# A change to a kernel

A Trainium2 kernel in raw Bass. Each change is traced through the code before it is run; then its result is given, and at the end why.

## The inputs

The reference program's inputs, by name, type and shape:

~~~text
x: float32 [16, 128, 160, 160]
L0_conv_proj_w: float32 [64, 128]
L0_conv_dw1_w3: float32 [64, 1, 3, 3]
L0_conv_dw1_b3: float32 [64]
L0_conv_dw1_w5: float32 [64, 1, 5, 5]
L0_conv_dw1_b5: float32 [64]
L0_conv_dw2_w7: float32 [64, 1, 7, 7]
L0_conv_dw2_b7: float32 [64]
L0_conv_dw2_w9: float32 [64, 1, 9, 9]
L0_conv_dw2_b9: float32 [64]
L0_conv_dw2_w11: float32 [64, 1, 11, 11]
L0_conv_dw2_b11: float32 [64]
L0_conv_att1_w: float32 [2, 64]
L0_conv_att1_b: float32 [2]
L0_conv_att2_w: float32 [3, 64]
L0_conv_att2_b: float32 [3]
L0_conv_sp_w: float32 [2, 2, 7, 7]
L0_conv_sp_b: float32 [2]
~~~

## The kernel

This version passes the check below. Parts that the changes do not touch are left out, as marked.

~~~python
from contextlib import ExitStack
import concourse.bass as bass
from concourse import mybir
ALU = mybir.AluOpType
ACT = mybir.ActivationFunctionType
AX = mybir.AxisListType
F32 = mybir.dt.float32
BF16 = mybir.dt.bfloat16
I32 = mybir.dt.int32
H = W = 160
PIX = H * W
C, C2 = 128, 64
K1 = (3, 5)
K2 = (7, 9, 11)
DIL = 3
Q1 = 4
RIN1, ROUT1 = 32, 28
NB1 = 6
T1 = W // Q1
TO1 = T1 + 1
N1 = NB1 * TO1
J1 = 11
WB1 = 8 * RIN1
NPH = DIL
RPH = 54
PO2 = 82
N2 = NPH * PO2
# ... lines 28 to 34 stand in the diff
NG = C2 // G
HROWS = NB1 * ROUT1
CHS = HROWS * W
CHUNK = 800
SUB = CHUNK // 2
FILLS = [(0, 7), (7, 14), (14, 20), (20, 27), (27, 34), (34, 40)]
NF = len(FILLS)
MAP_STEPS = 2 + 2 * C2
ROUTE_STEPS = 30
NEG = -3.4028235e38
SPB = 40
def conv_block(nc, x, proj_w, w1, b1, w2, b2, att1_w, att1_b, att2_w, att2_b, sp_w, sp_b, out):
    B = x.shape[0]
    ctx = ExitStack()
    with ctx:
        def sb(name, shape, dt=F32):
            return ctx.enter_context(nc.sbuf_tensor(name, shape, dt))
        def sem(name):
            return ctx.enter_context(nc.semaphore(name))
        def dram(name, shape, dt=F32):
            return nc.dram_tensor(name, shape, dt).ap()
        pad1_d = dram("pad1_d", (2 * C2 * J1, 64))
        pad2_d = dram("pad2_d", (3 * C2 * J2, 128))
        padsp_d = dram("padsp_d", (28, 128))
        band1_d = dram("band1_d", (RIN1, 2, C2, J1 * 32))
        band2_d = dram("band2_d", (64, 3, C2, J2 * 64))
        bandsp_d = dram("bandsp_d", (48, 28, 64))
        bias_d = dram("bias_d", (5, C2))
        att_d = dram("att_d", (B, C, CHS))
        map_d = dram("map_d", (B, 4, 168, W))
        gate_d = dram("gate_d", (B, 3, PIX), BF16)
        xs = sb("xs", [128, 2, RIN1, W])
# ... lines 67 to 73 stand in the diff
        dx = sb("dx", [128, 2, CHUNK])
        da = sb("da", [128, 2, CHUNK])
        gmix = sb("gmix", [128, 1920], BF16)
        gt = gmix[0:3, 0:2 * CHUNK].rearrange("p (a n) -> p a n", a=2)
        gparts = gmix[64:64 + SPB, :].rearrange("p (a n) -> p a n", a=3)
        ones3 = sb("ones3", [3, 128], BF16)
        wsp = sb("wsp", [128, 7, 128])
        acc1 = sb("acc1", [128, 2, N1])
        acc2 = sb("acc2", [128, 2, N2])
        mina = sb("mina", [128, 4, W + 6])
        work = sb("work", [128, (NB1 + NPH) * W])
        nat1 = work[:, 0:NB1 * W]
        nat2 = work[:, NB1 * W:(NB1 + NPH) * W]
        minb = work[:, 0:4 * W].rearrange("p (b w) -> p b w", b=4)
        sg = work[64:64 + SPB, 0:2 * 640].rearrange("p (o n) -> p o n", o=2)
        wnat = sb("wnat", [C2, 285])
        spw = sb("spw", [1, 196])
        projt = sb("projt", [C, C2])
        a1t = sb("a1t", [C2, 2])
        a2t = sb("a2t", [C2, 3])
        b1n = sb("b1n", [C2, 2])
        attb = sb("attb", [1, 5])
# ... lines 96 to 102 stand in the diff
        swin = sb("swin", [C2, 5, 5])
        wmul = sb("wmul", [C2, 25 + 9])
        pooled = sb("pooled", [C2, 3])
        lg = sb("lg", [1, 32])
        idx = sb("idx", [1, 2], I32)
        psP = [ctx.enter_context(nc.psum_tensor(f"psP{i}", [128, 512], F32)) for i in range(2)]
        ps1 = [ctx.enter_context(nc.psum_tensor(f"psConv1_{i}", [128, 512], F32)) for i in range(2)]
        ps2 = [ctx.enter_context(nc.psum_tensor(f"psConv2_{i}", [128, 512], F32)) for i in range(2)]
        psG = [ctx.enter_context(nc.psum_tensor(f"psGate{i}", [128, 512], F32)) for i in range(2)]
        xpf = xp[:, :, :, :].rearrange("p c b t -> p (c b t)")
        pad1 = xpf[0:C2, 0:2 * J1 * 64].rearrange("p (v j z) -> p v j z", v=2, j=J1)
        o2 = 2 * J1 * 64
        pad2 = xpf[0:C2, o2:o2 + 3 * J2 * 128].rearrange("p (v j z) -> p v j z", v=3, j=J2)
        o3 = o2 + 3 * J2 * 128
        padsp = xpf[0:1, o3:o3 + 28 * 128].rearrange("p (r z) -> p r z", z=128)
        oS = o3 + 28 * 128
        waits_met = sem("waits_met")
        s_wnat = sem("s_wnat")
        s_padzero = sem("s_padzero")
        s_pad = sem("s_pad")
        s_pad_d = sem("s_pad_d")
        s_band = sem("s_band")
        s_init = sem("s_init")
        s_wsp = sem("s_wsp")
# ... lines 127 to 133 stand in the diff
        stats_ready = sem("stats_ready")
        stats_mm = sem("stats_mm")
        route_steps = sem("route_steps")
        pool_ready = sem("pool_ready")
        logits_mm = sem("logits_mm")
# ... lines 139 to 146 stand in the diff
        conv2_mm = sem("conv2_mm")
        conv2_evac = sem("conv2_evac")
        acc2_steps = sem("acc2_steps")
        att1_stored = [sem(f"att1_stored{i}") for i in range(2)]
        att2_stored = [sem(f"att2_stored{i}") for i in range(2)]
        nat_ready = sem("nat_ready")
        maps_stored = sem("maps_stored")
        min_loaded = sem("min_loaded")
        min_steps = sem("min_steps")
# ... lines 156 to 164 left out
        def wait(eng, s, value):
            if isinstance(value, int) and value <= 0:
                return
            eng.wait_ge(s, value)
        def wait_alone(eng, s, value):
            if isinstance(value, int) and value <= 0:
                return
            eng.wait_ge(s, value)
            eng.sem_inc(waits_met)
        def repeat(eng, lo, hi, body, written=0):
            for i in range(lo, min(lo + written, hi)):
                body(i)
            if lo + written < hi:
                with eng.Fori(lo + written, hi) as i:
                    body(i)
# ... lines 180 to 187 left out
        def neg_step(ap, count):
            return bass.AP(ap.tensor, ap.offset, [list(ap.ap[0]), [-1, count]])
        block = ctx.enter_context(nc.Block())
        @block.sync
        def _(sp):
            with nc.allow_non_contiguous_dma(reason="small weights, once"):
# ... lines 194 to 198 left out
                sp.dma_start(spw[:, :], bass.AP(sp_w.tensor, sp_w.offset, [[196, 1], [1, 196]])).then_inc(s_wnat, 16)
                sp.dma_start(projt[:, :], proj_w.rearrange("o c -> c o")).then_inc(s_wnat, 16)
                sp.dma_start(a1t[:, :], att1_w.rearrange("o c -> c o")).then_inc(s_wnat, 16)
                sp.dma_start(a2t[:, :], att2_w.rearrange("o c -> c o")).then_inc(s_wnat, 16)
                for v in range(2):
                    sp.dma_start(b1n[:, v:v + 1], bass.AP(b1[v].tensor, 0, [[1, C2], [1, 1]])).then_inc(s_wnat, 16)
                sp.dma_start(attb[:, 0:2], bass.AP(att1_b.tensor, 0, [[2, 1], [1, 2]])).then_inc(s_wnat, 16)
                sp.dma_start(attb[:, 2:5], bass.AP(att2_b.tensor, 0, [[3, 1], [1, 3]])).then_inc(s_wnat, 16)
                sp.dma_start(spbt[:, :], bass.AP(sp_b.tensor, 0, [[0, 128], [1, 2]])).then_inc(s_wnat, 16)
                for v, b in enumerate((*b1, *b2)):
                    sp.dma_start(bias_d[v:v + 1, :], bass.AP(b.tensor, 0, [[C2, 1], [1, C2]])).then_inc(s_wnat, 16)
# ... lines 210 to 216 stand in the diff
            def load_w1(s, g, v1, q):
                wait(sp, conv1_mm, s * 32 + 2 * g - 2)
# ... lines 219 to 239 stand in the diff
                px = bass.ds((2 * g + cp) * CHUNK, CHUNK)
                xf = x[sd].rearrange("c h w -> c (h w)")
                sp.dma_start(dx[:, cp, :], xf[:, px]).then_inc(d_loaded[cp], 16)
                sp.dma_start(da[:, cp, :], att_d[sd, :, px]).then_inc(d_loaded[cp], 16)
                sp.dma_start(gt[:, cp, :], gate_d[sd, :, px]).then_inc(d_loaded[cp], 16)
            for b in range(2):
                load_x(0, b)
            sp.wait_ge(s_pad_d, 48)
            def expand(band, pad, rows, n, width):
                sp.dma_start(bass.AP(band.tensor, 0, [[width, n], [n * width, rows], [1, width]]),
                             bass.AP(pad.tensor, width - 1, [[2 * width, n], [-1, rows], [1, width]])).then_inc(s_band, 16)
            expand(band1_d, pad1_d, RIN1, 2 * C2 * J1, 32)
# ... lines 252 to 257 left out
            expand(band2_d, pad2_d, 64, 3 * C2 * J2, 64)
            for b in range(2, NB1):
                load_x(0, b)
            sp.wait_ge(s_band, 48)
            def sample(s, first, last):
                wait_alone(sp, idx_ready, s + 1)
                v1 = sp.value_load(idx[0:1, 0:1], min_val=0, max_val=1)
                v2 = sp.value_load(idx[0:1, 1:2], min_val=0, max_val=2)
                wait_alone(sp, conv1_evac, 32 * s)
                wait_alone(sp, acc1_steps, MAP_STEPS * s)
                wait_alone(sp, conv2_evac, 32 * s)
                wait_alone(sp, acc2_steps, MAP_STEPS * s)
                if first:
                    sp.wait_ge(s_wnat, 16 * 19)
                sp.dma_start(bias1[:, :], bias_d[bass.ds(v1, 1), :].partition_broadcast(128)
                             if False else bass.AP(bias_d.tensor, v1 * C2, [[0, 128], [1, C2]])).then_inc(bias_loaded, 16)
# ... lines 274 to 294 stand in the diff
                repeat(sp, 3, 5, groups)
# ... lines 296 to 312 stand in the diff
                sp.wait_ge(att2_stored[q], 512 * B)
            sp.wait_ge(gate_stored, 48 * B)
            def last_chunks(g):
                for cp in range(2):
                    load_chunk(B - 1, g, cp)
            repeat(sp, 0, NG, last_chunks)
        @block.gpsimd
        def _(pool):
            nc.gpsimd.memset(xpf[0:C2, 0:oS], 0.0).then_inc(s_padzero, 1)
            nc.gpsimd.memset(xs[:, 0, 0:2, :], 0.0).then_inc(x_zeroed, 1)
            nc.gpsimd.memset(st1[0:4 * B, 0, :], 0.0)
            nc.gpsimd.memset(wsp[:, :, :], 0.0)
            nc.gpsimd.memset(mina[:, :, :], 0.0)
            nc.gpsimd.memset(ones3[:, :], 1.0)
            nc.gpsimd.memset(ph[:, :, :, :, :], 0.0).then_inc(s_init, 1)
            pool.wait_ge(s_init, 1)
            md = map_d.rearrange("b m h w -> (b m) (h w)")
            pool.dma_start(md[:, 0:3 * W], st1[0:4 * B, 0, 0:3 * W]).then_inc(s_mapzero, 16)
            pool.dma_start(md[:, 163 * W:168 * W], st1[0:4 * B, 0, 0:5 * W]).then_inc(s_mapzero, 16)
# ... lines 332 to 353 stand in the diff
                of = out[sd].rearrange("c h w -> c (h w)")
                pool.dma_start(of[:, bass.ds((2 * g + cp) * CHUNK, CHUNK)], dx[:, cp, :]).then_inc(out_stored[cp], 16)
            def sample(s, first, last):
                def groups(h):
                    for q in range(2):
                        for cp in range(2):
                            store_chunk(s - 1, 2 * h + q, cp)
                if not first:
                    repeat(pool, 0, 3, groups, peel(s))
                if not last:
                    zero_rows(s + 1, 0)
# ... lines 365 to 374 stand in the diff
                    store_chunk(s - 1, 15, 0)
                    store_chunk(s - 1, 15, 1)
                pool.wait_ge(nat_ready, s + 1)
                if first:
                    pool.wait_ge(s_mapzero, 32)
                for m in range(2):
                    v = nat1[32 * m:32 * m + 28, :].rearrange("p (b w) -> p b w", w=W)
                    d = map_d[s, m, 3:3 + 140, :].rearrange("(b i) w -> i b w", i=ROUT1)
                    pool.dma_start(d, v[:, 0:5, :]).then_inc(maps_stored, 16)
                    pool.dma_start(map_d[s, m, 143:163, :], v[0:20, 5, :]).then_inc(maps_stored, 16)
                    v = nat2[64 * m:64 * m + RPH, :].rearrange("p (r w) -> p r w", w=W)
                    d = map_d[s, 2 + m, 3:3 + 159, :].rearrange("(i r) w -> i r w", r=NPH)
# ... lines 387 to 390 left out
                wait(pool, sp_mm, 2 * s)
                for m in range(2):
                    for k, t in enumerate((mina[:, :, 3:3 + W], minb)):
                        src = bass.AP(map_d.tensor, s * (4 * 168 * W) + (2 * k + m) * 168 * W,
                                      [[W, 48], [SPB * W, 4], [1, W]])
                        pool.dma_start(t[64 * m:64 * m + 48, :, :], src).then_inc(min_loaded, 16)
                pool.wait_ge(gate_steps, 6 * (s + 1))
                for k in range(3):
                    d = gate_d[s, k, :].rearrange("(b i w) -> i b w", i=SPB, w=W)
                    pool.dma_start(d, gparts[:, k, :].rearrange("p (b w) -> p b w", w=W)).then_inc(gate_stored, 16)
# ... lines 401 to 404 left out
            repeat(pool, 0, NG, last_chunks)
            for cp in range(2):
                pool.wait_ge(out_stored[cp], 16 * NG * B)
# ... lines 408 to 410 left out
        def _(act):
            act.wait_ge(s_pad, 3)
            act.dma_start(pad1_d.rearrange("(v c j) z -> c v (j z)", v=2, c=C2),
                          pad1.rearrange("p v j z -> p v (j z)")).then_inc(s_pad_d, 16)
            act.dma_start(padsp_d.rearrange("(a r) z -> a r z", a=1), padsp).then_inc(s_pad_d, 16)
            act.dma_start(pad2_d.rearrange("(v c j) z -> c v (j z)", v=3, c=C2),
                          pad2.rearrange("p v j z -> p v (j z)")).then_inc(s_pad_d, 16)
            act.wait_ge(s_pad_d, 48)
            def evac_proj(s, b2):
                for bb in range(2):
                    b = 2 * b2 + bb
                    for k, (t0, t1) in enumerate(FILLS):
                        n = (s * NB1 + b) * NF + k
                        act.wait_ge(proj_mm, n + 1)
                        dst = xp[:, :, b, t0:t1].rearrange("p c t -> p t c")
                        src = psP[k % 2][:, 0:64 * (t1 - t0)].rearrange("p (t c) -> p t c", c=C2)
                        nc.scalar.activation(dst, src, ACT.Identity).then_inc(proj_evac, 1)
            def evac_conv1(s, g, h, q):
                wait(act, att1_stored[q], 64 * (s * 8 + h))
                for pr in range(2):
                    P = s * 32 + 2 * g + pr
                    act.wait_ge(conv1_mm, P + 1)
                    for ch in range(2):
                        cc = 2 * pr + ch
                        ps = ps1[pr][:, ch * N1:(ch + 1) * N1].rearrange("p (b t) -> p b t", t=TO1)
                        dst = st1[32 * cc:32 * cc + ROUT1, q, :].rearrange("p (b t k) -> p b t k", b=NB1, k=Q1)
                        for k in range(Q1):
                            t0 = 1 if k < 2 else 0
                            ins = nc.scalar.activation(dst[:, :, :, (k + 2) % 4], ps[32 * k:32 * k + ROUT1, :, t0:t0 + T1],
                                                       ACT.Identity, bias=bias1[32 * k:32 * k + ROUT1, bass.ds(g * G + cc, 1)])
                    ins.then_inc(conv1_evac, 1)
                act.wait_ge(conv1_evac, s * 32 + 2 * g + 2)
                for cc in range(G):
# ... lines 444 to 454 stand in the diff
                        for k in range(2):
                            p0 = 2 if k == 0 else 0
# ... lines 457 to 474 stand in the diff
                        evac_conv2(s, 2 * h + q, h, q)
                repeat(act, 0, 7, groups, peel(s))
                if not last:
# ... lines 478 to 484 stand in the diff
                        wait(act, gate_steps, 6 * s)
                    for o in range(2):
                        ins = nc.scalar.activation(sg[:, o, 320 * hf:320 * hf + 320], psP[hf][64 * o:64 * o + SPB, 0:320],
                                                   ACT.Sigmoid, bias=spbt[64 * o:64 * o + SPB, o:o + 1])
                    ins.then_inc(sig_done, 1)
            samples(act, sample)
            for q in range(2):
                act.wait_ge(att1_stored[q], 512 * B)
                act.wait_ge(att2_stored[q], 512 * B)
        @block.tensor
        def _(pe):
            pe.wait_ge(s_wnat, 16 * 19)
            def project(s, b2):
                for bb in range(2):
                    b = 2 * b2 + bb
                    for k, (t0, t1) in enumerate(FILLS):
                        n = (s * NB1 + b) * NF + k
                        if k % 3 == 0:
                            pe.wait_ge(xr_ready, 2 * (s * NB1 + b) + k // 3 + 1)
                        wait(pe, proj_evac, n - 1)
                        for t in range(t0, t1):
                            lhsT = xr[:, Q1 * t:Q1 * t + Q1, :].rearrange("p q i -> p (q i)")
                            ins = nc.tensor.matmul(psP[k % 2][:, 64 * (t - t0):64 * (t - t0) + 64], lhsT, projt[:, :],
                                                   start=True, stop=True)
                        ins.then_inc(proj_mm, 1)
            def project_all(s):
                repeat(pe, 0, 3, lambda b2: project(s, b2), 1 if isinstance(s, int) and s == 0 else 0)
            def route(s):
                pe.wait_ge(stats_ready, s + 1)
                pe.wait_ge(proj_evac, NB1 * NF * (s + 1))
                nc.tensor.matmul(psP[0][0:C2, 0:25], projt[:, :], stats[:, :, :].rearrange("p r c -> p (r c)"),
                                 start=True, stop=True).then_inc(stats_mm, 1)
                wait_alone(pe, pool_ready, s + 1)
                for n, (o, m, rhs) in enumerate(((32, 2, a1t), (40, 3, a2t), (48, 3, a2t))):
                    ins = nc.tensor.matmul(psP[0][0:1, o:o + m], pooled[:, n:n + 1], rhs[:, :], start=True, stop=True)
                ins.then_inc(logits_mm, 1)
            def conv1(s, g, h, q):
                pe.wait_ge(w1_loaded[q], 64 * (s * 8 + h + 1))
                for pr in range(2):
                    wait(pe, acc1_steps, s * MAP_STEPS + 2 + 4 * (2 * g + pr - 1))
                    for ch in range(2):
                        cc = 2 * pr + ch
                        o = ps1[pr][:, ch * N1:(ch + 1) * N1].rearrange("p (b t) -> p b t", t=TO1)
                        rhs = xp[:, bass.ds(g * G + cc, 1), :, :].rearrange("p c b t -> p (c b) t")
                        nc.tensor.matmul(o[:, :, 0:T1], w1t[:, q, cc, 0:128], rhs, start=True, stop=False, skip_group_check=True)
                        ins = nc.tensor.matmul(o[:, :, 1:1 + T1], w1t[:, q, cc, 128:256], rhs, start=False, stop=True,
                                               skip_group_check=True)
# ... lines 532 to 550 stand in the diff
                wait(pe, d_done, 2 * ci)
                for sub in range(2):
                    nc.tensor.matmul(psG[sub][:, 0:SUB], ones3[:, :], gt[:, cp, sub * SUB:(sub + 1) * SUB],
                                     start=True, stop=True).then_inc(d_bc, 1)
            project_all(0)
            route(0)
            def sample(s, first, last):
                if first:
                    pe.wait_ge(s_init, 1)
# ... lines 560 to 562 left out
                def groups(h):
                    for q in range(2):
                        g = 2 * h + q
                        conv1(s, g + 2, h + 1, q)
                        if not first:
                            broadcast(s - 1, g, 0)
                        conv2(s, g, h, q, 0)
                        if not first:
                            broadcast(s - 1, g, 1)
                        conv2(s, g, h, q, 1)
                repeat(pe, 0, 7, groups, peel(s))
                if not last:
                    wait_alone(pe, sig_done, 2 * s)
                    project_all(s + 1)
                for q in range(2):
                    g = 14 + q
                    if not first:
                        broadcast(s - 1, g, 0)
                    conv2(s, g, 7, q, 0)
                    if not first:
                        broadcast(s - 1, g, 1)
                    conv2(s, g, 7, q, 1)
                if not last:
                    route(s + 1)
                    pe.wait_ge(idx_ready, s + 2)
                else:
                    wait(pe, sig_done, 2 * s)
                pe.wait_ge(min_steps, 3 * (s + 1))
                for hf in range(2):
                    for kw in range(7):
                        ins = nc.tensor.matmul(psP[hf][0:104, 0:320], wsp[0:112, kw, 0:104], mina[0:112, 2 * hf:2 * hf + 2, kw:kw + W],
                                               start=(kw == 0), stop=(kw == 6))
                    ins.then_inc(sp_mm, 1)
# ... lines 596 to 599 left out
            repeat(pe, 0, NG, last_chunks)
        @block.vector
        def _(dve):
# ... lines 603 to 605 left out
            for dst, ks, kmax, z0, jn in ((pad1, K1, 5, 31, 7), (pad2, K2, 11, 68, 11)):
                for v, k in enumerate(ks):
                    e = (kmax - k) // 2
                    for kh in range(k):
                        src = wnat[:, o + kh * k + k - 1:o + kh * k + k]
                        ins = nc.vector.tensor_copy(dst[:, v, jn - e - (k - 1):jn - e + 1, z0 - e - kh], neg_step(src, k))
                    o += k * k
                ins.then_inc(s_pad, 1)
            for kh in range(7):
                for i in range(2):
                    ins = nc.vector.tensor_copy(
# ... lines 617 to 638 stand in the diff
                    n[0] += 1
                    ins.then_inc(route_steps, 1)
                    dve.wait_ge(route_steps, s * ROUTE_STEPS + n[0])
                dve.wait_ge(stats_mm, s + 1)
                step(nc.vector.tensor_copy(psx[:, :, :].rearrange("p r c -> p (r c)"), psP[0][0:C2, 0:25]))
                for dst, src, ax in ((srow, psx, 0), (swin, srow, 1)):
                    def line(t, k):
                        return t[:, k, :] if ax == 0 else t[:, :, k]
                    step(nc.vector.tensor_copy(line(dst, 2), line(src, 0)))
                    step(nc.vector.tensor_tensor(line(dst, 1), line(src, 0), line(src, 4), ALU.subtract))
                    step(nc.vector.tensor_tensor(line(dst, 0), line(dst, 1), line(src, 3), ALU.subtract))
                    step(nc.vector.tensor_tensor(line(dst, 3), line(src, 0), line(src, 1), ALU.subtract))
                    step(nc.vector.tensor_tensor(line(dst, 4), line(dst, 3), line(src, 2), ALU.subtract))
                step(nc.vector.tensor_tensor(wmul[:, 0:9].rearrange("p (a b) -> p a b", a=3),
                                             wnat[:, 0:9].rearrange("p (a b) -> p a b", a=3), swin[:, 1:4, 1:4], ALU.mult))
                step(nc.vector.tensor_tensor(wmul[:, 9:34], wnat[:, 9:34], swin[:, :, :].rearrange("p a b -> p (a b)"), ALU.mult))
                step(nc.vector.tensor_reduce(pooled[:, 1:2], wmul[:, 0:9], AX.X, ALU.add))
                step(nc.vector.tensor_reduce(pooled[:, 2:3], wmul[:, 9:34], AX.X, ALU.add))
                step(nc.vector.tensor_scalar(pooled[:, 1:3], pooled[:, 1:3], 1.0 / PIX, None, ALU.mult))
                step(nc.vector.tensor_tensor(pooled[:, 1:3], pooled[:, 1:3], b1n[:, :], ALU.add))
                nc.vector.tensor_scalar(pooled[:, 0:1], psx[:, 0, 0:1], 1.0 / PIX, None, ALU.mult).then_inc(pool_ready, 1)
                dve.wait_ge(logits_mm, s + 1)
                step(nc.vector.tensor_tensor(lg[:, 0:2], psP[0][0:1, 32:34], attb[:, 0:2], ALU.add))
                step(nc.vector.tensor_tensor(lg[:, 2:5], psP[0][0:1, 40:43], attb[:, 2:5], ALU.add))
                step(nc.vector.tensor_tensor(lg[:, 5:8], psP[0][0:1, 48:51], attb[:, 2:5], ALU.add))
# ... lines 664 to 668 left out
                step(nc.vector.tensor_scalar(lg[:, 16:18], lg[:, 10:12], -1.0, 2.0, ALU.mult, ALU.add))
                step(nc.vector.tensor_tensor(lg[:, 18:20], lg[:, 16:18], lg[:, 14:16], ALU.mult))
                step(nc.vector.tensor_tensor(lg[:, 20:22], lg[:, 18:20], lg[:, 10:12], ALU.add))
                step(nc.vector.tensor_tensor(lg[:, 22:23], lg[:, 21:22], lg[:, 20:21], ALU.subtract))
                step(nc.vector.tensor_tensor(lg[:, 23:24], lg[:, 22:23], lg[:, 8:9], ALU.mult))
                step(nc.vector.tensor_tensor(lg[:, 9:10], lg[:, 23:24], lg[:, 20:21], ALU.add))
                wait(dve, bias_loaded, 32 * s)
# ... lines 676 to 683 left out
            def update_maps(s, g, pr, which):
                a, bias, ps, n, lanes, steps, evac = (
                    (acc1, bias1, ps1, N1, 128, acc1_steps, conv1_evac) if which == 1 else
                    (acc2, bias2, ps2, N2, 118, acc2_steps, conv2_evac))
                dve.wait_ge(evac, s * 32 + 2 * g + pr + 1)
                for ch in range(2):
                    src = ps[pr][0:lanes, ch * n:(ch + 1) * n]
                    bb = bias[0:lanes, bass.ds(g * G + 2 * pr + ch, 1)]
                    for m, op in ((0, ALU.add), (1, ALU.max)):
                        k = 2 + 2 * ch + m
                        dve.wait_ge(steps, s * MAP_STEPS + 4 * (2 * g + pr) + k - 1)
                        nc.vector.scalar_tensor_tensor(out=a[0:lanes, m, :], in0=src, scalar=bb, in1=a[0:lanes, m, :],
                                                       op0=ALU.add, op1=op).then_inc(steps, 1)
            def gate_chunk(sd, g, cp):
                ci = (sd * NG + g) * 2 + cp
                dve.wait_ge(d_loaded[cp], 48 * (sd * NG + g + 1))
                for sub in range(2):
                    px = slice(sub * SUB, (sub + 1) * SUB)
                    dve.wait_ge(d_bc, 2 * ci + sub + 1)
                    nc.vector.tensor_tensor(psG[sub][:, 0:SUB], psG[sub][:, 0:SUB], da[:, cp, px], ALU.mult).then_inc(d_mul, 1)
                for sub in range(2):
                    px = slice(sub * SUB, (sub + 1) * SUB)
                    dve.wait_ge(d_mul, 2 * ci + sub + 1)
                    nc.vector.tensor_tensor(dx[:, cp, px], psG[sub][:, 0:SUB], dx[:, cp, px], ALU.add).then_inc(d_done, 1)
            def copy_out_maps(s):
                dve.wait_ge(acc1_steps, MAP_STEPS * (s + 1))
                dve.wait_ge(acc2_steps, MAP_STEPS * (s + 1))
                wait(dve, maps_stored, 160 * s)
                for m in range(2):
                    a = acc1[:, m, :].rearrange("p (b t) -> p b t", t=TO1)
                    d = nat1[32 * m:32 * m + ROUT1, :].rearrange("p (b t k) -> p b t k", b=NB1, k=Q1)
                    for k in range(Q1):
                        t0 = 1 if k < 2 else 0
                        nc.vector.tensor_copy(d[:, :, :, (k + 2) % 4], a[32 * k:32 * k + ROUT1, :, t0:t0 + T1])
                    a = acc2[:, m, :].rearrange("p (r t) -> p r t", t=PO2)
                    d = nat2[64 * m:64 * m + RPH, :].rearrange("p (r t k) -> p r t k", r=NPH, k=2)
                    for k in range(2):
                        p0 = 2 if k == 0 else 0
                        ins = nc.vector.tensor_copy(d[:, :, :, 1 - k], a[64 * k:64 * k + RPH, :, p0:p0 + 80])
                ins.then_inc(nat_ready, 1)
            def combine_maps(s):
                dve.wait_ge(min_loaded, 64 * (s + 1))
                px = slice(3, 3 + W)
                nc.vector.tensor_tensor(mina[64:112, :, px], mina[64:112, :, px], minb[64:112, :, :], ALU.max).then_inc(min_steps, 1)
                nc.vector.tensor_tensor(mina[0:48, :, px], mina[0:48, :, px], minb[0:48, :, :], ALU.add).then_inc(min_steps, 1)
                dve.wait_ge(min_steps, 3 * s + 2)
                nc.vector.tensor_scalar(mina[0:48, :, px], mina[0:48, :, px], 1.0 / C, None, ALU.mult).then_inc(min_steps, 1)
            def gate(s):
                dve.wait_ge(sig_done, 2 * (s + 1))
                wait(dve, gate_stored, 48 * s)
                nc.vector.tensor_tensor(sg[:, 0, :], sg[:, 0, :], sg[:, 1, :], ALU.add).then_inc(gate_steps, 1)
                for k in range(3):
                    dve.wait_ge(gate_steps, 6 * s + 2 * k + 1)
                    nc.vector.tensor_copy(gparts[:, k, :], sg[:, k % 2, :]).then_inc(gate_steps, 1)
                    if k < 2:
# ... lines 739 to 746 stand in the diff
                init_maps(s)
                dve.wait_ge(bias_loaded, 32 * (s + 1))
# ... lines 749 to 778 stand in the diff
                if not last:
                    route(s + 1)
                combine_maps(s)
                gate(s)
            samples(dve, sample)
            def last_chunks(g):
                for cp in range(2):
                    gate_chunk(B - 1, g, cp)
            repeat(dve, 0, NG, last_chunks)
# ... lines 788 to 809 left out
~~~

## The check

Each version is built for the chip and then run in the instruction-level simulator with its race detector on. The run must end, and the outputs must be finite and agree with the reference within bounds. A version can fail by a data race, a semaphore race, a deadlock, NaN or inf, wrong values, a read of memory that it has not written, or a refusal by the build. The simulator fills memory that was never written with NaN and refuses most reads of bytes that still belong to an earlier tile.

## Change 1, to the kernel above

~~~diff
--- before.py
+++ after.py
@@ -28,7 +28,7 @@
 PADL = 3
 PW = W + 2 * PADL
 J2 = 13
-WB2 = 12 * 64
+WB2 = J2 * 64
 SHIFTS2 = (0, -1, -2, -3, 1, 2)
 RANGE2 = {0: (0, 82), -1: (2, 82), -2: (5, 82), -3: (8, 82), 1: (0, 77), 2: (0, 74)}
 G = 4
@@ -67,7 +67,7 @@
         xr = sb("xr", [128, W, RIN1])
         xp = sb("xp", [128, C2, NB1, T1])
         w1t = sb("w1t", [128, 2, G, WB1])
-        w2t = sb("w2t", [128, 2, 2, WB2])
+        w2t = sb("w2t", [128, G, WB2])
         st1 = sb("st1", [128, 2, NB1 * W])
         st2 = sb("st2", [128, 2, 2, NPH * W])
         ph = sb("ph", [128, 2, G, NPH, PW])
@@ -96,7 +96,7 @@
         spbt = sb("spbt", [128, 2])
         bias1 = sb("bias1", [128, C2])
         bias2 = sb("bias2", [128, C2])
-        part = sb("part", [128, NB1, 5])
+        part = sb("part", [128, NB1, 6])
         stats = sb("stats", [128, 5, 5])
         psx = sb("psx", [C2, 5, 5])
         srow = sb("srow", [C2, 5, 5])
@@ -127,7 +127,6 @@
         s_mapzero = sem("s_mapzero")
         x_loaded = [sem(f"x_loaded{i}") for i in range(2)]
         x_zeroed = sem("x_zeroed")
-        stats_done = sem("stats_done")
         xr_ready = sem("xr_ready")
         proj_mm = sem("proj_mm")
         proj_evac = sem("proj_evac")
@@ -139,8 +138,10 @@
         idx_ready = sem("idx_ready")
         bias_loaded = sem("bias_loaded")
         w1_loaded = [sem(f"w1_loaded{i}") for i in range(2)]
-        w2_loaded = [sem(f"w2_loaded{i}") for i in range(2)]
+        w2_loaded = [sem(f"w2_loaded{i}") for i in range(G)]
+        w2_copied = sem("w2_copied")
         ph_loaded = [sem(f"ph_loaded{i}") for i in range(2)]
+        ph_copied = sem("ph_copied")
         conv1_mm = sem("conv1_mm")
         conv1_evac = sem("conv1_evac")
         acc1_steps = sem("acc1_steps")
@@ -210,7 +211,6 @@
             def load_x(s, b):
                 jb = s * NB1 + b
                 wait(sp, xr_ready, 2 * (jb - 1))
-                wait(sp, stats_done, jb - 1)
                 lo, hi = max(0, ROUT1 * b - 2), min(H, ROUT1 * b + 30)
                 i0 = lo - (ROUT1 * b - 2)
                 sp.dma_start(xs[:, b % 2, i0:i0 + hi - lo, :], x[s, :, lo:hi, :]).then_inc(x_loaded[b % 2], 16)
@@ -219,21 +219,18 @@
                 for k in range(Q1):
                     src = band1_d[:, v1, bass.ds(g * G, G), (3 - k) * 32:(3 - k) * 32 + WB1]
                     sp.dma_start(w1t[32 * k:32 * k + 32, q, :, :], src).then_inc(w1_loaded[q], 16)
-            def load_w2(s, g, v2, pr):
-                wait(sp, conv2_mm, s * 32 + 2 * g + pr - 1)
-                for k in range(2):
-                    src = band2_d[:, v2, bass.ds(g * G + 2 * pr, 2), (1 - k) * 64:(1 - k) * 64 + WB2]
-                    sp.dma_start(w2t[64 * k:64 * k + 64, pr, :, :], src).then_inc(w2_loaded[pr], 16)
+            def load_w2(s, g, v2, cc):
+                wait(sp, conv2_mm, s * C2 + G * g + cc - 3)
+                sp.dma_start(w2t[0:64, cc, :], band2_d[:, v2, bass.ds(g * G + cc, 1), :].rearrange("i c z -> i (c z)")
+                             ).then_inc(w2_loaded[cc], 16)
             def load_phases(s, g, h, q):
-                wait(sp, conv2_mm, s * 32 + 2 * g - 2)
+                wait(sp, conv2_mm, s * C2 + G * g - G)
                 sp.wait_ge(att1_stored[q], 64 * (s * 8 + h + 1))
-                for k in range(2):
-                    o = PADL - DIL * k
-                    for i0, n, r in ((0, 48, NPH), (48, 5, NPH), (53, 1, 1)):
-                        for cc in range(G):
-                            src = att_d[s, g * G + cc, :].rearrange("(i r w) -> i r w", r=NPH, w=W)
-                            sp.dma_start(ph[64 * k + i0:64 * k + i0 + n, q, cc, 0:r, o:o + W],
-                                         src[i0:i0 + n, 0:r, :]).then_inc(ph_loaded[q], 16)
+                for r in range(NPH):
+                    for i0, n in ((0, 48), (48, 6 if r == 0 else 5)):
+                        src = bass.AP(att_d.tensor, s * (C * CHS) + g * (G * CHS) + (i0 * NPH + r) * W,
+                                      [[NPH * W, n], [CHS, G], [1, W]])
+                        sp.dma_start(ph[i0:i0 + n, q, :, r, PADL:PADL + W], src).then_inc(ph_loaded[q], 16)
             def load_chunk(sd, g, cp):
                 n = sd * NG + g
                 wait(sp, out_stored[cp], 16 * n)
@@ -274,21 +271,32 @@
                 sp.dma_start(bias2[:, :], bass.AP(bias_d.tensor, v2 * C2 + 2 * C2, [[0, 128], [1, C2]])).then_inc(bias_loaded, 16)
                 load_w1(s, 0, v1, 0)
                 load_w1(s, 1, v1, 1)
+                load_w2(s, 0, v2, 0)
+                load_w2(s, 0, v2, 1)
+                load_phases(s, 0, 0, 0)
                 if not first:
                     for q in range(2):
                         wait_alone(sp, att1_stored[q], 512 * s)
                         wait_alone(sp, att2_stored[q], 512 * s)
                     wait_alone(sp, gate_stored, 48 * s)
+                def conv2_loads(g, h, q, last_group=False, between=None):
+                    if not last_group:
+                        load_phases(s, g + 1, h + q, 1 - q)
+                    load_w2(s, g, v2, 2)
+                    load_w2(s, g, v2, 3)
+                    if not first:
+                        load_chunk(s - 1, g, 0)
+                    if between is not None:
+                        between()
+                    if not last_group:
+                        load_w2(s, g + 1, v2, 0)
+                        load_w2(s, g + 1, v2, 1)
+                    if not first:
+                        load_chunk(s - 1, g, 1)
                 def groups(h):
                     for q in range(2):
                         load_w1(s, 2 * h + 2 + q, v1, q)
-                        load_phases(s, 2 * h + q, h, q)
-                        load_w2(s, 2 * h + q, v2, 0)
-                        if not first:
-                            load_chunk(s - 1, 2 * h + q, 0)
-                        load_w2(s, 2 * h + q, v2, 1)
-                        if not first:
-                            load_chunk(s - 1, 2 * h + q, 1)
+                        conv2_loads(2 * h + q, h, q)
                 repeat(sp, 0, 3, groups, peel(s))
                 if not last:
                     load_x(s + 1, 0)
@@ -296,17 +304,12 @@
                 if not last:
                     load_x(s + 1, 1)
                 repeat(sp, 5, 7, groups)
-                for q in range(2):
-                    load_phases(s, 14 + q, 7, q)
-                    load_w2(s, 14 + q, v2, 0)
-                    if not first:
-                        load_chunk(s - 1, 14 + q, 0)
-                    if q == 0 and not last:
+                def rest_of_x():
+                    if not last:
                         for b in range(2, NB1):
                             load_x(s + 1, b)
-                    load_w2(s, 14 + q, v2, 1)
-                    if not first:
-                        load_chunk(s - 1, 14 + q, 1)
+                conv2_loads(14, 7, 0, between=rest_of_x)
+                conv2_loads(15, 7, 1, last_group=True)
             samples(sp, sample)
             for q in range(2):
                 sp.wait_ge(att1_stored[q], 512 * B)
@@ -332,22 +335,9 @@
             def zero_rows(s, b):
                 jb = s * NB1 + b
                 wait_alone(pool, xr_ready, 2 * (jb - 1))
-                wait_alone(pool, stats_done, jb - 1)
                 rows = slice(0, 2) if b == 0 else slice(H - (ROUT1 * b - 2), RIN1)
                 nc.gpsimd.memset(xs[:, b % 2, rows, :], 0.0).then_inc(x_zeroed, 1)
-            def rearrange_x(s, b):
-                jb = s * NB1 + b
-                pool.wait_ge(x_loaded[b % 2], 16 * (3 * s + b // 2 + 1))
-                if b == 0 or b == NB1 - 1:
-                    pool.wait_ge(x_zeroed, 2 * s + (1 if b == 0 else 2))
-                for hf in range(2):
-                    wait_alone(pool, proj_mm, NF * (jb - 1) + 3 * hf + 3)
-                    w = slice(hf * 80, hf * 80 + 80)
-                    nc.gpsimd.tensor_copy(xr[:, w, :].rearrange("p w i -> p i w"), xs[:, b % 2, :, w]).then_inc(xr_ready, 1)
-            for b in range(NB1):
-                if b == NB1 - 1:
-                    zero_rows(0, b)
-                rearrange_x(0, b)
+            zero_rows(0, NB1 - 1)
             def store_chunk(sd, g, cp):
                 ci = (sd * NG + g) * 2 + cp
                 pool.wait_ge(d_done, 2 * ci + 2)
@@ -365,10 +355,7 @@
                 if not first:
                     repeat(pool, 3, 7, groups)
                 if not last:
-                    for b in range(NB1):
-                        if b == NB1 - 1:
-                            zero_rows(s + 1, b)
-                        rearrange_x(s + 1, b)
+                    zero_rows(s + 1, NB1 - 1)
                 if not first:
                     store_chunk(s - 1, 14, 0)
                     store_chunk(s - 1, 14, 1)
@@ -444,11 +431,12 @@
                     d = att_d[s, g * G + cc, :].rearrange("(b i w) -> i b w", i=ROUT1, w=W)
                     act.dma_start(d, st1[32 * cc:32 * cc + ROUT1, q, :].rearrange("p (b w) -> p b w", w=W)
                                   ).then_inc(att1_stored[q], 16)
-            def evac_conv2(s, g, h, q):
+            def evac_conv2(s, g, h, q, last_group=False):
+                copy_w2(s, g, 2)
+                copy_w2(s, g, 3)
                 wait(act, att2_stored[q], 64 * (s * 8 + h))
                 for pr in range(2):
-                    P = s * 32 + 2 * g + pr
-                    act.wait_ge(conv2_mm, P + 1)
+                    act.wait_ge(conv2_mm, s * C2 + G * g + 2 * pr + 2)
                     for ch in range(2):
                         ps = ps2[pr][:, ch * N2:(ch + 1) * N2].rearrange("p (r t) -> p r t", t=PO2)
                         dst = st2[64 * ch:64 * ch + RPH, q, pr, :].rearrange("p (r t k) -> p r t k", r=NPH, k=2)
@@ -457,18 +445,26 @@
                             ins = nc.scalar.activation(dst[:, :, :, 1 - k], ps[64 * k:64 * k + RPH, :, p0:p0 + 80],
                                                        ACT.Identity, bias=bias2[64 * k:64 * k + RPH, bass.ds(g * G + 2 * pr + ch, 1)])
                     ins.then_inc(conv2_evac, 1)
+                    if pr == 0 and not last_group:
+                        copy_w2(s, g + 1, 0)
+                        copy_w2(s, g + 1, 1)
                 act.wait_ge(conv2_evac, s * 32 + 2 * g + 2)
                 for ch in range(2):
                     for i0, n in ((0, 48), (48, 6)):
                         d = bass.AP(att_d.tensor, s * (C * CHS) + (g * G + C2 + ch) * CHS + i0 * NPH * W,
                                     [[NPH * W, n], [2 * CHS, 2], [1, NPH * W]])
                         act.dma_start(d, st2[64 * ch + i0:64 * ch + i0 + n, q, :, :]).then_inc(att2_stored[q], 16)
+            def copy_w2(s, g, cc):
+                act.wait_ge(w2_loaded[cc], 16 * (s * NG + g + 1))
+                nc.scalar.copy(w2t[64:64 + RPH, cc, 64:WB2], w2t[0:RPH, cc, 0:WB2 - 64]).then_inc(w2_copied, 1)
             repeat(act, 0, 3, lambda b2: evac_proj(0, b2))
             act.wait_ge(s_mapzero, 32)
             def sample(s, first, last):
                 act.wait_ge(bias_loaded, 32 * (s + 1))
                 evac_conv1(s, 0, 0, 0)
                 evac_conv1(s, 1, 0, 1)
+                copy_w2(s, 0, 0)
+                copy_w2(s, 0, 1)
                 def groups(h):
                     for q in range(2):
                         evac_conv1(s, 2 * h + 2 + q, h + 1, q)
@@ -478,7 +474,7 @@
                     act.wait_ge(conv1_mm, 32 * (s + 1))
                     repeat(act, 0, 3, lambda b2: evac_proj(s + 1, b2))
                 for q in range(2):
-                    evac_conv2(s, 14 + q, 7, q)
+                    evac_conv2(s, 14 + q, 7, q, last_group=(q == 1))
                 for hf in range(2):
                     act.wait_ge(sp_mm, 2 * s + hf + 1)
                     if hf == 0:
@@ -532,19 +528,21 @@
                     ins.then_inc(conv1_mm, 1)
             def conv2(s, g, h, q, pr):
                 if pr == 0:
-                    pe.wait_ge(ph_loaded[q], 24 * 16 * (s * 8 + h + 1))
-                pe.wait_ge(w2_loaded[pr], 32 * (s * NG + g + 1))
+                    pe.wait_ge(ph_loaded[q], 96 * (s * 8 + h + 1))
+                    pe.wait_ge(ph_copied, s * NG + g + 1)
                 wait(pe, acc2_steps, s * MAP_STEPS + 2 + 4 * (2 * g + pr - 1))
                 for ch in range(2):
                     cc = 2 * pr + ch
+                    pe.wait_ge(w2_loaded[cc], 16 * (s * NG + g + 1))
+                    pe.wait_ge(w2_copied, s * C2 + G * g + cc + 1)
                     o = ps2[pr][0:118, ch * N2:(ch + 1) * N2].rearrange("p (r t) -> p r t", t=PO2)
                     for d in SHIFTS2:
                         lo, hi = RANGE2[d]
                         f = PADL + 2 * lo + 6 * d
-                        ins = nc.tensor.matmul(o[:, :, lo:hi], w2t[0:118, pr, ch, (4 - 2 * d) * 64:(4 - 2 * d) * 64 + 118],
+                        ins = nc.tensor.matmul(o[:, :, lo:hi], w2t[0:118, cc, (5 - 2 * d) * 64:(5 - 2 * d) * 64 + 118],
                                                ph[0:118, q, cc, :, f:f + 2 * (hi - lo) - 1:2],
                                                start=(d == 0), stop=(d == SHIFTS2[-1]), skip_group_check=True)
-                ins.then_inc(conv2_mm, 1)
+                    ins.then_inc(conv2_mm, 1)
             def broadcast(sd, g, cp):
                 ci = (sd * NG + g) * 2 + cp
                 pe.wait_ge(d_loaded[cp], 48 * (sd * NG + g + 1))
@@ -617,22 +615,32 @@
                         padsp[:, 14 * i:14 * i + 14, 63 - kh].rearrange("p (k o) -> p o k", o=2),
                         spw[:, :].rearrange("p (o i h w) -> p o i h w", o=2, i=2, h=7)[:, :, i, kh, :])
             ins.then_inc(s_pad, 1)
-            def stats_block(s, b):
-                q = b % 2
+            def take_x(s, b):
+                q, jb = b % 2, s * NB1 + b
                 dve.wait_ge(x_loaded[q], 16 * (3 * s + b // 2 + 1))
                 own = slice(2, 2 + (ROUT1 if b < NB1 - 1 else H - ROUT1 * (NB1 - 1)))
                 if b == 0 or b == NB1 - 1:
+                    dve.wait_ge(x_zeroed, 2 * s + (1 if b == 0 else 2))
                     r0, i0 = (1, 2) if b == 0 else (3, 20)
                     nc.vector.tensor_reduce(stats[:, r0:r0 + 2, 0], xs[:, q, i0:i0 + 2, :], AX.X, ALU.add)
                     nc.vector.tensor_copy(stats[:, r0:r0 + 2, 1:3], xs[:, q, i0:i0 + 2, 0:2])
                     nc.vector.tensor_copy(stats[:, r0:r0 + 2, 3:5], xs[:, q, i0:i0 + 2, W - 2:W])
-                nc.vector.tensor_reduce(part[:, b, 1:3], xs[:, q, own, 0:2].rearrange("p i w -> p w i"), AX.X, ALU.add)
-                nc.vector.tensor_reduce(part[:, b, 3:5], xs[:, q, own, W - 2:W].rearrange("p i w -> p w i"), AX.X, ALU.add)
-                nc.vector.tensor_reduce(part[:, b, 0:1], xs[:, q, own, :], AX.XY, ALU.add).then_inc(stats_done, 1)
+                nc.vector.tensor_reduce(part[:, b, 2:4], xs[:, q, own, 0:2].rearrange("p i w -> p w i"), AX.X, ALU.add)
+                nc.vector.tensor_reduce(part[:, b, 4:6], xs[:, q, own, W - 2:W].rearrange("p i w -> p w i"), AX.X, ALU.add)
+                for hf in range(2):
+                    wait(dve, proj_mm, NF * (jb - 1) + 3 * hf + 3)
+                    w = slice(hf * 80, hf * 80 + 80)
+                    dst = xr[:, w, :].rearrange("p w i -> p i w")
+                    nc.vector.tensor_scalar(dst[:, own, :], xs[:, q, own, w], 1.0, None, ALU.mult, ALU.add,
+                                            accum_out=part[:, b, hf:hf + 1])
+                    if own.stop < ROUT1 + 2:
+                        nc.vector.tensor_copy(dst[:, own.stop:ROUT1 + 2, :], xs[:, q, own.stop:ROUT1 + 2, w])
+                    nc.vector.tensor_copy(dst[:, 0:2, :], xs[:, q, 0:2, w])
+                    nc.vector.tensor_copy(dst[:, ROUT1 + 2:, :], xs[:, q, ROUT1 + 2:, w]).then_inc(xr_ready, 1)
             def stats_total(s):
-                dve.wait_ge(stats_done, NB1 * (s + 1))
-                nc.vector.tensor_reduce(stats[:, 0, :], part[:, :, :].rearrange("p b k -> p k b"), AX.X,
-                                        ALU.add).then_inc(stats_ready, 1)
+                dve.wait_ge(xr_ready, 2 * NB1 * (s + 1))
+                nc.vector.tensor_reduce(stats[:, 0, 1:5], part[:, :, 2:6].rearrange("p b k -> p k b"), AX.X, ALU.add)
+                nc.vector.tensor_reduce(stats[:, 0, 0:1], part[:, :, 0:2], AX.XY, ALU.add).then_inc(stats_ready, 1)
             def route(s):
                 n = [0]
                 def step(ins):
@@ -739,8 +747,13 @@
                         dve.wait_ge(gate_steps, 6 * s + 2 * k + 2)
                         nc.vector.tensor_tensor(sg[:, 1 - k % 2, :], sg[:, k % 2, :], gparts[:, k, :],
                                                 ALU.subtract).then_inc(gate_steps, 1)
+            def copy_phases(s, g, h, q):
+                dve.wait_ge(ph_loaded[q], 96 * (s * 8 + h + 1))
+                nc.vector.tensor_copy(ph[64:64 + RPH, q, :, :, 0:W].rearrange("p c r w -> p (c r) w"),
+                                      ph[0:RPH, q, :, :, PADL:PADL + W].rearrange("p c r w -> p (c r) w")
+                                      ).then_inc(ph_copied, 1)
             for b in range(NB1):
-                stats_block(0, b)
+                take_x(0, b)
             stats_total(0)
             route(0)
             def sample(s, first, last):
@@ -749,30 +762,29 @@
                 for g in range(2):
                     for pr in range(2):
                         update_maps(s, g, pr, 1)
+                copy_phases(s, 0, 0, 0)
+                def conv2_maps(g, h, q, last_group=False):
+                    for pr in range(2):
+                        if not first:
+                            gate_chunk(s - 1, g, pr)
+                        update_maps(s, g, pr, 2)
+                        if pr == 0 and not last_group:
+                            copy_phases(s, g + 1, h + q, 1 - q)
                 def groups(h):
                     for q in range(2):
                         g = 2 * h + q
                         for pr in range(2):
                             update_maps(s, g + 2, pr, 1)
-                        for pr in range(2):
-                            if not first:
-                                gate_chunk(s - 1, g, pr)
-                            update_maps(s, g, pr, 2)
+                        conv2_maps(g, h, q)
                 repeat(dve, 0, 3, groups, peel(s))
                 if not last:
-                    stats_block(s + 1, 0)
-                repeat(dve, 3, 5, groups)
-                if not last:
-                    stats_block(s + 1, 1)
-                repeat(dve, 5, 7, groups)
-                if not last:
-                    for b in range(2, NB1):
-                        stats_block(s + 1, b)
-                for g in (14, 15):
-                    for pr in range(2):
-                        if not first:
-                            gate_chunk(s - 1, g, pr)
-                        update_maps(s, g, pr, 2)
+                    take_x(s + 1, 0)
+                repeat(dve, 3, 7, groups)
+                if not last:
+                    for b in range(1, NB1):
+                        take_x(s + 1, b)
+                for q in range(2):
+                    conv2_maps(14 + q, 7, q, last_group=(q == 1))
                 if not last:
                     stats_total(s + 1)
                 copy_out_maps(s)
~~~

### Trace

1. Diff, in order.
- `WB2` 768 → 832 columns; `w2t` becomes `[128, G, 832]`, one slot per channel; `part` gets 6 columns.
- Semaphores: `stats_done` removed; `w2_loaded` has 4; `w2_copied` and `ph_copied` added.
- sync: `load_x` loses its `stats_done` wait; `load_w2` loads partitions 0:64 per channel; `load_phases` is 6 DMAs into partitions 0:54; `conv2_loads` reorders.
- gpsimd: `rearrange_x` removed; `zero_rows` kept.
- scalar: `copy_w2` fills `w2t[64:118]`.
- tensor: `conv2` increments `conv2_mm` per channel, with new waits and column base.
- vector: `take_x` merges statistics and `xr`; `copy_phases` fills `ph[64:118]`; loops reordered.

2. Space. `w2t` grows 3072 → 3328 floats (+1024 bytes per partition), `part` by 24. Bytes: xs 40960, xr 20480, xp 61440, w1t 8192, w2t 13312, st1 and st2 15360, ph 15936, dx and da 12800, gmix 3840, ones3 256, wsp 3584, acc1 and acc2 3936, mina 2656, work 5760, wnat 1140, spw 784, projt 256, bias1 and bias2 512, part 144, the rest about 600. The total is near 211,950; each rounded up to 32 bytes it is 212,448. The Trainium skill's SBUF page gives 224 KiB less 16 KiB of scratch, 212,992. It fits, narrowly.

3. Do the weight columns still match? Before, the lower half held band column z+64 and was read from (4-2d)·64, thus band (5-2d)·64. Now z is unshifted and read from (5-2d)·64: equal. The upper half gets `w2t[64:64 + RPH, cc, 64:WB2]` from `0:WB2 - 64`, so reading (5-2d)·64 yields band (4-2d)·64, as before. For d=2 the read spans 64–181; for d=-3 704–821. Upper columns 0–63 are unwritten, and no read reaches them. Partitions 54–63 come from the load; 64+54 = 118 ends the read.

4. Phases. `i0 = 48` takes 6 rows for r=0, else 5; so partition 53 is loaded only for r=0, as the old `(53, 1, 1)` did. The offset (i0·3+r)·160 matches the old `(i r w)` view. The copy puts columns 3:163 at 0:160 of partitions 64:118, the old o = 0 case. Partition 53 for r=1,2 copies zeros from the `ph` memset. Is the memset before the first DMA? The load waits on `att1_stored[0]`; its stores follow `s_mapzero` on scalar, which gpsimd issues after `s_init`. Closed.

5. Counts of `w2t`. `s * C2 + G * g + cc - 3` is exactly the end of channel cc of group g-1 (4(g-1)+cc+1). Group 0 in sample 0 gives -3..0, skipped; g=1, cc=0 gives 1; g=15, cc=3 gives 60. The matmul waits `w2_copied`, so the reload also follows the copy's read, and the copy follows `w2_loaded`, so its write follows the old matmul. Copy order is (0,0),(0,1), then per group 2, 3, next 0, 1: the total 4g+cc+1 agrees, with 64 per sample.

6. Counts of `ph`. Six DMAs give 96. `load_phases` for g waits 4g-4, which is groups through g-2 done, the previous user of that buffer. g=0 in sample s waits 64s-4, group 14 of the sample before. `conv2` waits `ph_copied`, so the copy's read is inside this chain. `h + q, 1 - q` with g=2h+1 gives g+1=2h+2, index h+1, buffer 0; for 14 it gives 15, 7, 1. Copies: one before the loop plus 15 equals 16 per sample.

7. Can the loop lock? For group g sync waits on `att1_stored` of g+1, whose evacuation precedes scalar's `evac_conv2` of g-1. Loads (g,2) and (g,3) need at most 4g. Scalar copies them before waiting 4g+2. PE's first half needs only copies 0 and 1, made during group g-1. Then `load_w2(g+1,0)` needs 4g+1 and (g+1,1) needs 4g+2, both reached without channels 2 and 3. `load_chunk(...,0)` ahead of these waits on the store of g-1, already computed. `load_chunk(...,1)` follows 4g+2, and PE's second broadcast comes after that half. No cycle.

8. Early `load_phases(s, 0, 0, 0)`: it follows the w1 loads and bias loads, which conv1 and its evacuation need. Sample s's projection used x loaded in sample s-1. The end of sample s-1 on the other engines needs no later sync load. Closed.

9. Tail. `rest_of_x` waits on `xr_ready` through block b-2; vector runs `take_x` 1..5 before groups 14 and 15; PE runs `project_all` after group 13; scalar evacuates there. gpsimd reaches `zero_rows(s+1, 5)` after chunk 13, waiting for block 3. Vector's block 5 needs that zeroing and nothing of chunk 14. At start-up `zero_rows(0, 5)` waits for 8, four blocks, with the `s_mapzero` DMAs already issued. No cycle.

10. `take_x` bytes. Rows written to `xr` are 2:30, 0:2 and 30:32; for b=5 they are 2:22, 22:30, 0:2 and 30:32. All 32 are covered; b=0 and b=5 wait on `x_zeroed` (2s+1, 2s+2). For jb=1 the wait is 3, then 6, which is PE finished with columns 0:80, then 80:160. `xr_ready` sits on the last copy, after the statistics reads, and so replaces `stats_done` in `load_x` and `zero_rows`.

11. Is `accum_out` sound? `tensor_scalar` multiplies by 1.0 with add as its second operation and a `[128,1]` output, one per block and half; the Trainium skill names a `tensor_scalar` form with an accumulator output. The sum covers own rows only, fp32. Columns 2:4 and 4:6 feed `stats[:, 0, 1:5]`; 0:2 over six blocks gives the total. `stats_total` waits for 12(s+1), after every accumulator write. No unwritten `part` byte is read.

12. PSUM: scalar waits 4g+2·pr+2, so both halves of the `ps2[pr]` bank are finished before it reads. PE reuses the bank behind `acc2_steps`, itself behind the evacuation. Partition bases 0 and 64 of the new copies have 54 lanes and one input each, so the two-input quadrant hazard does not arise.

13. Nothing found fails. The riskiest new access is scalar's copy into `w2t[64:118]` beside the matmuls, closed by the `conv2_mm` wait at `load_w2` and the `w2_copied` wait in `conv2`. Residual doubt lies in the accumulator form and the narrow SBUF margin. The forecast is a pass.

Verdict before the run: it passes the check (chance of passing: 84 in 100).

### Result

The version passed the check.

## Why change 1 passed

A near version deadlocked:

~~~text
DeadlockException: Deadlock detected!
simulate(): machine quiescent with 17 timeline(s) still parked — deadlock:
  core 0 I-12862: parked on SemWait { wait: SyncWait { sync_type: semaphore, id: 109, ant_name: Some("x_loaded0"), wait_mode: sem_ge_imm, wait_value: Some(80), wait_reg: None }, receive_overhead_ns: 7 }
  core 0 I-16754: parked on SemWait { wait: SyncWait { sync_type: semaphore, id: 135, ant_name: Some("conv2_mm"), wait_mode: sem_ge_imm, wait_value: Some(57), wait_reg: None }, receive_overhead_ns: 0 }
[cut]
~~~

From that version to this one:

~~~diff
--- before.py
+++ after.py
@@ -280,5 +280,5 @@
                         wait_alone(sp, att2_stored[q], 512 * s)
                     wait_alone(sp, gate_stored, 48 * s)
-                def conv2_loads(g, h, q, last_group=False):
+                def conv2_loads(g, h, q, last_group=False, between=None):
                     if not last_group:
                         load_phases(s, g + 1, h + q, 1 - q)
@@ -287,4 +287,6 @@
                     if not first:
                         load_chunk(s - 1, g, 0)
+                    if between is not None:
+                        between()
                     if not last_group:
                         load_w2(s, g + 1, v2, 0)
@@ -303,8 +305,9 @@
                     load_x(s + 1, 1)
                 repeat(sp, 5, 7, groups)
-                conv2_loads(14, 7, 0)
-                if not last:
-                    for b in range(2, NB1):
-                        load_x(s + 1, b)
+                def rest_of_x():
+                    if not last:
+                        for b in range(2, NB1):
+                            load_x(s + 1, b)
+                conv2_loads(14, 7, 0, between=rest_of_x)
                 conv2_loads(15, 7, 1, last_group=True)
             samples(sp, sample)
~~~

The easiest break was sync's order near the end of a sample. PE runs `project_all(s + 1)` after group 13 and before `conv2` of group 14. That projection needs `xr_ready` from every block, and vector's `take_x` needs sync's `load_x` for each block.

In the near version, `conv2_loads(14, 7, 0)` had to run to its end before `load_x` of blocks 2 to 5. It includes `load_w2(g + 1, v2, 0)`, which for g + 1 = 15 waits for 4·15 + 0 − 3 = 57. That count is group 14's first channel, which PE reaches only after the projection.

The message fits: `conv2_mm` at 57 in sample 0, and `x_loaded0` at 80 = 16·(3·1 + 1 + 1), which is `take_x(1, 2)`. The message does not name the engines, but in the printed code only sync's `load_w2` waits for an odd count of `conv2_mm`, and only vector's `take_x` waits on `x_loaded`.

Here `between()` comes before that load. Ahead of it stand only `load_phases` for 15 (waits 56), `load_w2` of (14, 2) and (14, 3) (55 and 56) and chunk 14's first load. All are met by group 13 and earlier work. In the original kernel the x loads followed `load_w2(s, 14 + q, v2, 0)` and came before `load_phases` and `load_w2` for group 15. The rule, that a queue stuck on a wait issues nothing behind it, comes from the code and the message.

On a chip. No chip run of this version is shown, and a pass in the simulator leaves that open.

The trace in hindsight. Step 9 decided it and found the chain of x loads, `take_x` and `project_all`, but left out where `between()` stands relative to `load_w2` of group 15. Step 7's general count, "`load_w2(g+1,0)` needs 4g+1", was not run for g = 14, where 57 lies beyond the projection; that gap is the near version's deadlock.

False, step 2: "the rest about 600" is 740, and "near 211,950" is 212,088. The rounded 212,448 recounts correctly, a few hundred bytes below about 208 KiB.

The pass settles, for the build and simulator, step 13's doubts about the accumulator form and the SBUF margin. Step 8's claims about conv1 and the end of a sample lean partly on left-out lines, such as PE's 560 to 562 and gpsimd's 387 to 390.

To carry over. When prefetch loads for the next group move earlier on a queue that also carries the next sample's input, run each wait at the last groups and check whether its count lies beyond work that needs the loads queued behind it.
